# Two-layer graph network: gated edge messages, then relational means both ways

A Trainium2 kernel in raw Bass, and a series of changes to it. Each change is traced through the code, then its result is given.

The kernel runs an edge-gated message layer and then a relational layer with a forward and a backward mean over 3125 nodes, held as 25 blocks of 128, and 100000 edges, cut into 196 supertiles of 512. The Pool engine gathers table rows by indirect DMA, PE multiplies split float32r operands and sums edges into PSUM through one-hot matrices, and the Vector engine adds those sums into `acc`. The Scalar engine rounds high parts and copies projections out of the five `pslots` banks, and SP loads weights and stores projections and results. A packed window per supertile gives its first and last node block and a running count of further blocks. Hand-placed semaphores order the engines' work; for each k, `s_xoh`, `s_xagg` and `s_xadd` start with offsets of 25, 25 and 26, and the scan behind the packed counts starts at 25 to match.

## The inputs

The reference program's inputs, by name, type and shape:

~~~text
x: float32 [3125, 256]
src: int32 [100000]
dst: int32 [100000]
edge_attr_64: float32 [100000, 64]
edge_type_16: int32 [100000]
L0_gnn_W1: float32 [320, 256]
L0_gnn_b1: float32 [256]
L0_gnn_W2: float32 [256, 256]
L0_gnn_b2: float32 [256]
L0_gnn_Wg: float32 [320, 256]
L0_gnn_bg: float32 [256]
L0_gnn_gamma: float32 [256]
L0_gnn_beta: float32 [256]
L1_gnn_Wf: float32 [16, 256, 256]
L1_gnn_Wb: float32 [16, 256, 256]
L1_gnn_loop_weight: float32 [256, 256]
L1_gnn_forward_bias: float32 [256]
L1_gnn_backward_bias: float32 [256]
L1_gnn_self_bias: float32 [256]
~~~

## The kernel

This version passes the check below. Parts that the changes do not touch are left out, as marked.

~~~python
import concourse.bass as bass
from concourse import mybir
from contextlib import ExitStack
F32 = mybir.dt.float32
F32R = mybir.dt.float32r
I32 = mybir.dt.int32
ALU = mybir.AluOpType
ACT = mybir.ActivationFunctionType
AX = mybir.AxisListType
RMAX = bass.bass_isa.ReduceOp.max
P = 128
NODES, H, DE, RELS = 3125, 256, 64, 16
EDGES = 100000
NB = -(-NODES // P)
NPAD = NB * P
LAST = NODES - (NB - 1) * P
J = 4
SE = J * P
ST = -(-EDGES // SE)
COLS = ST * J
HK = H // P
AW = H + 2
NQ = RELS
EPS = 1e-5
NW = 12
XA = 10
GB = 5
TS = 4
OB = 6
SI = COLS // 8
S1 = 12
T1 = 2 * SI + NQ // 2 + 1
S2 = SI // 4 + 1
T2 = T1 + 2 * SI + 4
RG = 4
RI = P // RG
RR = COLS // RG
RP = ST // RG
GS = 4
QS = 24
RS = 12
HS = 6
RF = 8
assert ST == GS + QS * NQ // 2 and QS % GS == 0 and QS == NB - 1
assert ST % 2 == 0 and NQ % 2 == 0 and NB % 5 == 0 and (NB - 1) % OB == 0
assert ST % GS == 0 and COLS % RG == 0 and ST % RG == 0 and SI == S1 * (NQ // 2) + 2 == 2 * (S2 + QS)
assert (ST - GS) % RS == 0 and (ST - GS) % (2 * RF) == 0 and 2 * QS % RF == 0
def gnn_program(nc, x, dst_l, src_l, typ_l, ea_t, W1, b1, W2, b2, Wg, bg, gamma, beta,
                Wrel, Wl, fbias, bbias, sbias, out):
    ptab = nc.dram_tensor("ptab", (NPAD, 2 * H), F32, kind="Internal").ap()
    proj = [nc.dram_tensor(f"proj{d}", (RELS * NPAD, H), F32, kind="Internal").ap() for d in range(2)]
    sorted1 = nc.dram_tensor("sorted1", (P, COLS), F32, kind="Internal").ap()
    sorted2 = nc.dram_tensor("sorted2", (P, COLS), F32, kind="Internal").ap()
    ctx = ExitStack()
    with ctx:
        def sb(name, shape, dt=F32):
            return ctx.enter_context(nc.sbuf_tensor(name, shape, dt))
        def pb(name, shape):
            return ctx.enter_context(nc.psum_tensor(name, shape, F32))
        def sem(name):
            return ctx.enter_context(nc.semaphore(name))
        res = sb("res", [P, NB, H])
        acc = sb("acc", [P, NB, AW])
        stats = sb("stats", [P, NB, 6])
        mv = sb("mv", [P, NB, 2])
        rstd = sb("rstd", [P, NB])
        nmr = sb("nmr", [P, NB])
        inv = sb("inv", [P, NB])
        eps_t = sb("eps_t", [P, 1])
        ones_c = sb("ones_c", [P, 1])
        ws = sb("ws", [P, 2, 2, 2 * H], F32R)
        w2s = ws[:, 0, :, :].rearrange("p c (k f) -> p c k f", k=HK)
        wbs = ws[:, 1, :, :]
        bias_k = sb("bias_k", [P, 2, H], F32R)
        ones_k = sb("ones_k", [P, P], F32R)
        some = sb("some", [P, NB])
        rows_a = sb("rows_a", [P, 4 * H])
        brow, gamma_b, beta_b = rows_a[:, 0:2 * H], rows_a[:, 2 * H:3 * H], rows_a[:, 3 * H:4 * H]
        rows_b = sb("rows_b", [P, 4 * H])
        fbias_b, sbias_b = rows_b[:, 0:H], rows_b[:, H:2 * H]
# ... lines 81 to 96 left out
        gate = fa[:, 4096:6144].rearrange("p (a j f) -> p a j f", a=2, j=J)
        ea = fa[:, 8192:8192 + SE].rearrange("p (a e) -> p a e", a=2)
        dst_i, typ_i = (fa[:, n * COLS:(n + 1) * COLS].bitcast(I32) for n in range(2))
        wbraw = fa[:, 2400:2912]
        tstage = fa[:, 4096:4096 + TS * 512].rearrange("p (a f) -> p a f", a=TS)
        scr = [fa[:, 1568:1568 + COLS], fa[:, 3072:3072 + COLS]]
        w2raw = fa[:, 7232:7744]
        wtop = fa[:, 9216:10240].rearrange("p (k f) -> p k f", k=HK)
        bias_raw = fa[0:2, 6144:6144 + 2 * H].rearrange("p (d f) -> p d f", d=2)
        bias_raw2 = fa[DE:DE + 2, 6144:6144 + H].rearrange("p (d f) -> p d f", d=1)
        gbuf = [t.rearrange("p (j f) -> p j f", j=J) for t in
                [fa[:, n * J * H:(n + 1) * J * H] for n in range(GS)]
                + [rows_a[:, :], ws[:, 1, :, :].bitcast(F32).rearrange("p c f -> p (c f)"), rows_b[:, :],
                   ws[:, 0, :, :].bitcast(F32).rearrange("p c f -> p (c f)")]]
        pstage = [fa[:, 4224 + n * 512:4736 + n * 512].rearrange("p (r f) -> p r f", r=2) for n in range(5)]
        wlraw = fa[:, 7232:7744]
        src_blk = fa[:, 7232:7232 + COLS]
        wraw = fa[:, 8192:10240].rearrange("p (a k r f) -> p a k r f", a=2, k=HK, r=2)
        wred = fa[:, 6800:6800 + 2 * ST].rearrange("p (a s) -> p a s", a=2)
# ... lines 116 to 121 left out
        HALVES = (slice(0, DE), slice(DE, 2 * DE))
# ... lines 123 to 125 left out
        onehot0 = hr[:, 9248:9248 + 3 * SE].rearrange("p (a j n) -> p a j n", a=3, j=J)
        hT = hr[:, 0:12800].rearrange("p (c k n) -> p c k n", c=2, k=HK)
        wsp = hr[:, 12800:16896].rearrange("p (a c k f) -> p a c k f", a=2, c=2, k=HK)
        wtops = hr[:, 12800:14848].rearrange("p (c k f) -> p c k f", c=2, k=HK)
        hTt = hr[:, 14848:15872].rearrange("p (a c k n) -> p a c k n", a=2, c=2, k=HK)
        slot_iota, slot_base = srt[:, 0:P].bitcast(I32), srt[:, P:P + NB].bitcast(I32)
        raw2 = hr[:, 0:RS * J * AW].bitcast(F32).rearrange("p (a j f) -> p a j f", a=RS, j=J)
        onehot2 = [fa[:, c:c + 2 * SE].rearrange("p (j n) -> p j n", j=J) for c in (8192, 9216, 4224, 5248, 2064, 3096)]
        further_onehot = fa[:, 6272:6272 + SE].rearrange("p (j n) -> p j n", j=J)
        PARTS = ((1, 0), (0, 1), (0, 0))
        pu = pb("pu", [P, HK, SE])
        pg = pb("pg", [P, J, H])
        pc = pb("pc", [P, J, H])
        pa = pb("pa", [P, 2, SE])
        pslots = [pu[:, 0, :], pu[:, 1, :], pg[:, 0:2, :].rearrange("p j f -> p (j f)"),
                  pg[:, 2:4, :].rearrange("p j f -> p (j f)"), pc[:, 0:2, :].rearrange("p j f -> p (j f)")]
        pair_sums = [pu[:, :, :], pg[:, :, :].rearrange("p (a j) f -> p a (j f)", a=2), pa[:, :, :]]
        further_sums = pc[:, 0:2, :].rearrange("p j f -> p (j f)")
        iota_p, fbias_p = pc[:, 2, :], pc[:, 3, :]
# ... lines 145 to 147 left out
        s_wthi = sem("s_wthi")
        s_wtlo = sem("s_wtlo")
        s_thi = sem("s_thi")
        s_xlast = sem("s_xlast")
        s_idx = sem("s_idx")
        s_w = sem("s_w")
        s_xzero = sem("s_xzero")
        s_dve = sem("s_dve")
        s_pool = sem("s_pool")
        s_go = sem("s_go")
        s_var = [sem(f"s_var{k}") for k in range(3)]
        s_std = [sem(f"s_std{k}") for k in range(3)]
        s_norm = [sem(f"s_norm{k}") for k in range(3)]
        s_x1 = sem("s_x1")
        s_w2 = sem("s_w2")
        s_split = sem("s_split")
        s_eah = sem("s_eah")
        s_eal = sem("s_eal")
        s_ulo = sem("s_ulo")
# ... lines 167 to 194 left out
        s_msg = sem("s_msg")
        s_mhi = sem("s_mhi")
        s_mlo = sem("s_mlo")
        s_oh = [sem(f"s_oh{k}") for k in range(3)]
        s_agg = [sem(f"s_agg{k}") for k in range(3)]
        s_add = [sem(f"s_add{k}") for k in range(3)]
        s_xoh = [sem(f"s_xoh{k}") for k in range(3)]
        s_xadd = [sem(f"s_xadd{k}") for k in range(3)]
        s_ones = sem("s_ones")
        s_xagg = [sem(f"s_xagg{k}") for k in range(3)]
        s_self = sem("s_self")
        s_sb = sem("s_sb")
        s_selfadd = sem("s_selfadd")
        s_zero = [sem(f"s_zero{k}") for k in range(2)]
        s_wrel = [sem(f"s_wrel{k}") for k in range(2)]
        s_proj = sem("s_proj")
        s_pev = [sem(f"s_pev{k}") for k in range(5)]
        s_pst = [sem(f"s_pst{k}") for k in range(5)]
        s_g1 = [sem(f"s_g1_{k}") for k in range(2)]
        s_mean = sem("s_mean")
        s_final = sem("s_final")
        s_out = sem("s_out")
        block = ctx.enter_context(nc.Block())
        def past(s, n):
            return not isinstance(s, int) or s >= n
        def group(g):
            return range(GB * g, GB * (g + 1))
        def turned(k, b):
            bank = (pa[:, 0, 0:H], pa[:, 1, 0:H], pc[:, 2, :])[b % (3 if k else 2)]
            return bank.rearrange("p (k n) -> p k n", k=HK)
        def evacuate(eng, copy, q, b):
            n = b % 5
            eng.wait_ge(s_proj, NB * q + b + 1)
            if b >= 5:
                eng.wait_ge(s_pst[n], 16 * (5 * q + b // 5))
            elif past(q, 1):
                eng.wait_ge(s_pst[n], 16 * 5 * q)
            copy(pstage[n].rearrange("p r f -> p (r f)"), pslots[n]).then_inc(s_pev[n], 1)
        def supertiles(eng):
            yield 0, 0, 0
# ... lines 235 to 238 left out
        def windows_of(eng, k, s, n):
            _, words = nc.values_load_multi_w_load_instructions(
                win[k][0:1, bass.ds(s, n)], engines=(eng.engine,), min_val=0, max_val=(1 << 24) - 1,
                skip_runtime_bounds_check_because="the program packs them")
            return [(bounded(eng, w & 31), bounded(eng, (w >> 5) & 31), (w >> 10) & 0x3FFF) for w in words]
        def bounded(eng, v):
            return eng.snap(nc.s_assert_within(v, 0, NB - 1, skip_runtime_bounds_check_because="they are blocks' numbers"))
# ... lines 246 to 252 left out
        def _(sp):
            for c, (b0, b1_) in enumerate(((0, XA), (XA, NB - 1))):
                sp.dma_start(res[:, b0:b1_, :], x[b0 * P:b1_ * P, :].rearrange("(b p) f -> p b f", p=P)).then_inc(s_x[c], 16)
            sp.wait_ge(s_xzero, 1)
            sp.dma_start(res[0:LAST, NB - 1, :], x[(NB - 1) * P:NODES, :]).then_inc(s_xlast, 16)
            for t, a in ((gamma_b, gamma), (beta_b, beta), (sbias_b, sbias), (fbias_b, fbias)):
                sp.dma_start(t[:, :], a.to_broadcast([P, H])).then_inc(s_w, 16)
            for b in range(NB):
                sp.wait_ge(s_tabc, b + 1)
# ... lines 262 to 270 left out
            def load_weights(q, par):
                for kk in range(HK):
                    sp.dma_start(wraw[:, par, kk, :, :],
                                 wv[bass.ds(q, 1), :, kk, :, :].rearrange("q p r f -> (q p) r f")).then_inc(s_wrel[par], 16)
            def store_projections(q, d):
                for b in range(NB):
                    n = b % 5
                    sp.wait_ge(s_pev[n], 5 * q + b // 5 + 1)
                    sp.dma_start(pv[d][bass.ds(q - d * (NQ // 2), 1), :, b, :, :].rearrange("q p r f -> (q p) r f"),
                                 pstage[n]).then_inc(s_pst[n], 16)
            def relations(i, d, last=False):
                for u in range(2):
                    q = 2 * i + u
                    store_projections(q, d)
                    if not last:
                        sp.wait_ge(s_wlo, q + 1)
                        load_weights(q + 2, u)
# ... lines 288 to 314 left out
            for b in range(0, NB - 1, OB):
                sp.wait_ge(s_final, b + OB)
                sp.dma_start(out[b * P:(b + OB) * P, :].rearrange("(b p) f -> p b f", p=P), res[:, b:b + OB, :]).then_inc(s_out, 16)
            sp.wait_ge(s_final, NB)
            sp.dma_start(out[(NB - 1) * P:NODES, :], res[0:LAST, NB - 1, :]).then_inc(s_out, 16)
            sp.wait_ge(s_out, 16 * ((NB - 1) // OB + 1))
        @block.gpsimd
        def _(pool):
            nc.gpsimd.iota(slot_iota, pattern=[[1, P]], base=0, channel_multiplier=0)
            nc.gpsimd.iota(slot_base, pattern=[[P, NB]], base=0, channel_multiplier=0)
            nc.gpsimd.memset(ident[:, :], 0.0).then_inc(s_pool, 1)
            pool.wait_ge(s_pool, 1)
            nc.gpsimd.affine_select(out=ident[:, :], in_=ident[:, :], compare_op=ALU.not_equal, fill=1.0,
                                    base=0, pattern=[[-1, P]], channel_multiplier=1).then_inc(s_memset, 1)
            def reduce_windows(k):
                pool.wait_ge(s_wmm[k], 1)
                nc.gpsimd.partition_all_reduce(wall[k].rearrange("p a s -> p (a s)"),
                                               wred.rearrange("p a s -> p (a s)"), P, RMAX).then_inc(s_wall[k], 1)
            for k in range(3):
                for c, more in ((s_xoh[k], 0), (s_xagg[k], 0), (s_xadd[k], 1)):
                    pool.sem_inc(c, NB + more)
            reduce_windows(0)
            for k in range(TS):
                pool.wait_ge(s_tabst[k], 16 * -(-(NB - k) // TS))
            pool.wait_ge(s_idx, 48)
            nc.gpsimd.tensor_copy(slot[:, 0:2, :].rearrange("p a j -> p (a j)"), src_t[:, 0:2 * J]).then_inc(s_plan, 1)
            pool.wait_ge(s_ready, 1)
            def gather_nodes(s, n):
                if past(s, 2):
                    pool.wait_ge(s_u, s - 1)
                    pool.wait_ge(s_gsum, s - 1)
                pool.wait_ge(s_plan, s if past(s, 2) else 1)
                pool.sem_inc(s_go, 1)
                for j in range(J):
                    if j == J // 2 and past(s, 3):
                        pool.wait_ge(s_msg, s - 2)
                        pool.sem_inc(s_go, 1)
                    pool.indirect_dma_start(pbuf[:, n % 2, j, :], None, ptab[:, :],
# ... lines 353 to 360 left out
                gather_nodes(n, n)
            with pool.Fori(1, ST // GS - 1) as i:
                for n in range(GS):
                    gather_nodes(GS * i + n, n)
            for n in range(GS):
                gather_nodes(ST - GS + n, n)
            pool.wait_ge(s_zero[0], 1)
            def gather_rows(buffer, table, rows, s, landed):
                for j in range(J):
                    pool.indirect_dma_start(buffer[:, j, 0:H], None, table,
                                            bass.IndirectOffsetOnAxis(ap=rows[:, J * s + j:J * s + j + 1], axis=0)
                                            ).then_inc(landed, 16)
            for n in range(5):
                pool.wait_ge(s_pst[n], 16 * 5 * (NQ // 2))
            pool.wait_ge(s_sb, 1)
            for s in range(ST):
                if s >= RF:
                    pool.wait_ge(s_agg[1], s - RF + 2)
                if s == RF - 1:
                    pool.wait_ge(s_self, NB)
                gather_rows(gbuf[s % RF], proj[0][:, :], row_src, s, s_gath[1][s % RF])
            reduce_windows(1)
            for n in range(5):
                pool.wait_ge(s_pst[n], 16 * 5 * NQ)
            for s in range(ST):
                if s >= RS:
                    pool.wait_ge(s_agg[2], s - RS + 2)
                gather_rows(raw2[:, s % RS, :, :], proj[1][:, :], row_dst, s, s_gath[2][s % RS])
        @block.scalar
        def _(act):
            def sqrt_var(k, g, b0, b1_):
                act.wait_ge(s_var[k], g + 1)
                nc.scalar.activation(rstd[:, b0:b1_], mv[:, b0:b1_, 1], ACT.Sqrt, bias=eps_t[:, 0:1]).then_inc(s_std[k], 1)
# ... lines 394 to 402 left out
            for n, b in enumerate((b1, bg)):
                act.dma_start(brow[:, n * H:(n + 1) * H], b.to_broadcast([P, H])).then_inc(s_wt, 16)
            for t, a in ((dst_i, dst_l), (src_t, src_l), (typ_i, typ_l)):
                act.dma_start(t[:, :], a).then_inc(s_idx, 16)
            for n, w in enumerate((W1, Wg)):
                for h in range(2):
                    act.dma_start(wbraw[h * DE:(h + 1) * DE, n * H:(n + 1) * H], w[H:H + DE, :]).then_inc(s_w, 16)
            act.dma_start(w2raw.rearrange("p (k f) -> p k f", k=HK), W2.rearrange("(k p) f -> p k f", p=P)).then_inc(s_w, 16)
            for d, bias in enumerate((b2, bbias)):
                act.dma_start(bias_raw[:, d, :], bias.to_broadcast([2, H])).then_inc(s_w, 16)
            act.dma_start(bias_raw2[:, 0, :], b2.to_broadcast([2, H])).then_inc(s_w, 16)
            def table_high(b):
                act.wait_ge(s_tr[0], b + 1)
                if b >= 2:
                    act.wait_ge(s_tab, b - 1)
                nc.scalar.copy(hTt[:, b % 2, 0, :, :], pa[:, b % 2, 0:H].rearrange("p (k n) -> p k n", k=HK)).then_inc(s_thi, 1)
            act.wait_ge(s_wt, 64)
            nc.scalar.copy(wtops[:, 0, :, :], wtop).then_inc(s_wthi, 1)
            sqrt_var(0, 0, 0, XA)
            normalise(0, 0, res, ACT.Relu)
# ... lines 423 to 429 left out
            def features_high(s, par, pair):
                act.wait_ge(s_ea[par], 16 * (pair + 1))
                if past(s, 2):
                    act.wait_ge(s_u, s - 1)
                    act.wait_ge(s_g, s - 1)
                nc.scalar.copy(eas[:, par, 0, :], ea[:, par, :]).then_inc(s_eah, 1)
            def relu_high(s, par):
                act.wait_ge(s_u, s + 1)
# ... lines 438 to 442 left out
            def gates(s, par):
                act.wait_ge(s_gsum, s + 1)
                nc.scalar.activation(gate[:, par, :, :], gate[:, par, :, :], ACT.Sigmoid).then_inc(s_gate, 1)
            def messages_high(s, par):
                act.wait_ge(s_msg, s + 1)
                if past(s, 2):
                    act.wait_ge(s_add[0], s - 1)
                nc.scalar.copy(msg[:, par, 0, :, :], gate[:, par, :, :]).then_inc(s_mhi, 1)
            def l0_quad(r, first=False, last=False):
                for u in range(GS):
                    if not (last and u == GS - 1):
# ... lines 454 to 465 left out
            def transposed_high(b):
                act.wait_ge(s_tr[1], b + 1)
                nc.scalar.copy(hT[:, 0, :, b * P:(b + 1) * P], turned(1, b)).then_inc(s_hhi, 1)
            def relations(i, next_i):
                for u in range(2):
                    if next_i is True or u == 0:
                        weights_high(2 * i + u + 1, 1 - u, i + u)
                    for b in range(NB):
                        evacuate(act, nc.scalar.copy, 2 * i + u, b)
            def weights_high(q, par, half):
                act.wait_ge(s_wrel[par], 16 * HK * (half + 1))
                if past(q, 2):
                    act.wait_ge(s_proj, NB * (q - 1))
# ... lines 479 to 497 left out
                node_group(g)
            weights_high(2, 0, 1)
            for b in range(NB):
                evacuate(act, nc.scalar.copy, 1, b)
            with act.Fori(1, NQ // 4) as i:
                relations(i, True)
            with act.Fori(NQ // 4, NQ // 2 - 1) as i:
                relations(i, True)
            relations(NQ // 2 - 1, False)
            for b in range(NB):
                act.wait_ge(s_mean, b + 1)
                nc.scalar.copy(acc[:, b, :], iota[:, 0:1].to_broadcast([P, AW])).then_inc(s_zero[1], 1)
        @block.tensor
        def _(pe):
            def transposes(k, b):
                pe.wait_ge(s_h[2 * k], b + 1)
                buffers = 3 if k else 2
                if b >= buffers:
                    pe.wait_ge(s_hT[k], b - buffers + 1)
                for kk in range(HK):
                    last = nc.tensor.transpose(turned(k, b)[:, kk, :], acc[:, b, kk * P:(kk + 1) * P], ident[:, :])
                last.then_inc(s_tr[k], 1)
            def table(b):
# ... lines 521 to 527 left out
                last.then_inc(s_tab, 1)
            def own(b):
                if b >= 2:
                    pe.wait_ge(s_selfadd, b - 1)
# ... lines 532 to 539 left out
            for b in range(NB):
                if b + 1 < NB:
                    transposes(0, b + 1)
                table(b)
            pe.wait_ge(s_tabc, NB)
            pe.wait_ge(s_ready, 1)
            def core_bias(s):
                if past(s, 1):
                    pe.wait_ge(s_msg, s)
                for h, half in enumerate(HALVES):
                    nc.tensor.matmul(pc[:, 2 * h:2 * h + 2, :], ones_k[half, :], bias_k[half, 0:1, :].to_broadcast([DE, 2, H]),
                                     start=True, stop=False)
            def edge_products(s, par, pair):
                pe.wait_ge(s_eal, s + 1)
                if past(s, 1):
                    pe.wait_ge(s_gsum, s)
                for jj in range(2):
                    for n, (a, c) in enumerate(PARTS):
                        for h, half in enumerate(HALVES):
                            last = nc.tensor.matmul(pg[:, 2 * h + jj, :], eas[half, par, a, jj * P:(jj + 1) * P],
                                                    wbs[half, c, H:2 * H], start=(jj == n == 0), stop=(jj == 1 and n == 2))
                last.then_inc(s_g, 1)
                if past(s, 1):
                    pe.wait_ge(s_ulo, s)
                for kk in range(HK):
                    for n, (a, c) in enumerate(PARTS):
                        for h, half in enumerate(HALVES):
                            nc.tensor.matmul(pu[:, h, kk * SE // 2:(kk + 1) * SE // 2], wbs[half, c, kk * P:(kk + 1) * P],
                                             eas[half, par, a, :], start=(kk == n == 0), stop=False)
                if past(s, 2):
                    core_bias(s - 1)
                pe.wait_ge(s_gath[0][par], 16 * J * (pair + 1))
                for kk in range(HK):
                    for j in range(J):
                        at = kk * SE // 2 + j % 2 * P
                        last = nc.tensor.matmul(pu[:, j // 2, at:at + P], pbuf[:, par, j, kk * P:(kk + 1) * P],
                                                ident[:, :], is_transpose=True, start=False, stop=(kk == 1 and j % 2 == 1))
                last.then_inc(s_u, 1)
# ... lines 578 to 594 left out
            def sum_edges(k, s, par, rows, arrived, w):
                lo, hi, wx = w
                pe.wait_ge(s_oh[k], s + 1)
                pe.wait_ge(*arrived)
                if past(s, 2):
                    pe.wait_ge(s_add[k], s - 1)
                pe.wait_ge(s_xadd[k], wx + lo + 1)
                products(k, par, par, rows).then_inc(s_agg[k], 1)
            def sum_further(k, par, rows, w):
                lo, hi, wx = w
                with pe.If(hi > lo):
                    with pe.Fori(lo + 1, hi + 1) as b:
                        pe.wait_ge(s_xadd[k], wx + b)
                        pe.wait_ge(s_xoh[k], wx + b)
                        products(k, 1 - par, 2, rows).then_inc(s_xagg[k], 1)
            def counted(par):
                return [msg_all[:, par, 0, :, :], msg[:, par, 1, :, :]]
            def sum_messages(s, par, w):
                sum_edges(0, s, par, counted(par), (s_mlo, s + 1), w)
            def sum_messages_further(par, w):
                sum_further(0, par, counted(par), w)
            def sum_projections(k, s, n, rnd, w):
                sum_edges(k, s, n % 2, [gbuf[n]], (s_gath[k][n], 16 * J * (rnd + 1)), w)
                sum_further(k, n % 2, [gbuf[n]], w)
            def sum_backward(s, n, rnd, w):
                lo, hi, wx = w
                def products2(out, keys):
                    for j in range(J):
                        last = nc.tensor.matmul(out[:, 0:AW], keys[:, j, :], raw2[:, n, j, :], start=(j == 0), stop=(j == J - 1))
                    return last
                pe.wait_ge(s_oh[2], s + 1)
                pe.wait_ge(s_gath[2][n], 16 * J * (rnd + 1))
                if past(s, 3):
                    pe.wait_ge(s_add[2], s - 2)
                for c in range(2):
                    last = products2(pair_sums[n % 3][:, c, :], onehot2[n % HS][:, :, c * P:(c + 1) * P])
                last.then_inc(s_agg[2], 1)
                with pe.If(hi > lo + 1):
                    with pe.Fori(lo + 2, hi + 1) as b:
                        pe.wait_ge(s_xadd[2], wx + b)
                        pe.wait_ge(s_xoh[2], wx + b)
                        products2(further_sums, further_onehot).then_inc(s_xagg[2], 1)
            edge_products(0, 0, 0)
            edge_products(1, 1, 0)
# ... lines 639 to 641 left out
            pe.wait_ge(s_win[0], 1)
            def l0_pair(i, first=False):
                w = ([None] if first else []) + windows_of(pe, 0, 2 * i - 3 + first, 3 - first)
                for u in range(2):
# ... lines 646 to 657 left out
            for u in range(2):
                sum_messages(ST - 2 + u, u, w[u + 1])
                sum_messages_further(u, w[u + 1])
            def project(q, u, b, d):
                n = b % 5
                if b >= 5 or past(q, 1):
                    pe.wait_ge(s_pev[n], 5 * q + b // 5)
                if d:
                    nc.tensor.matmul(pslots[n].rearrange("p (r f) -> p r f", r=2), ones_k[:, :],
                                     bias_k[:, 1:2, :].to_broadcast([P, 2, H]), start=True, stop=False)
                for m, (a, c) in enumerate(PARTS):
                    for kk in range(HK):
                        last = nc.tensor.matmul(pslots[n], hT[:, a, kk, b * P:(b + 1) * P], wsp[:, u, c, kk, :],
                                                start=(not d and m == 0 and kk == 0), stop=(m == 2 and kk == HK - 1))
                last.then_inc(s_proj, 1)
            def forward_relations(i):
                for u in range(2):
                    pe.wait_ge(s_wlo, 2 * i + u + 1)
                    for b in range(NB):
                        project(2 * i + u, u, b, 0)
# ... lines 678 to 691 left out
            for b in range(NB):
                own(b)
            pe.wait_ge(s_selfadd, NB)
            for n, w in enumerate(windows_of(pe, 0, 0, GS)):
                sum_projections(1, n, n, 0, w)
            with pe.Fori(0, NQ // 4) as i:
                for u in range(2):
                    q = 2 * i + NQ // 2 + u
                    pe.wait_ge(s_wlo, q + 1)
                    project(q, u, 0, 1)
                    for m in range(QS):
                        project(q, u, m + 1, 1)
                        t = QS * u + m
                        if m % GS == 0:
                            w = windows_of(pe, 0, 2 * QS * i + GS + t, GS)
                        sum_projections(1, 2 * QS * i + GS + t, (GS + t) % RF, 2 * QS // RF * i + (GS + t) // RF, w[m % GS])
            pe.wait_ge(s_win[1], 1)
            w4 = windows_of(pe, 1, 0, GS)
            pe.wait_ge(s_ones, 1)
            for n, w in enumerate(w4):
                sum_backward(n, n, 0, w)
# ... lines 713 to 716 left out
        def _(dve):
            n_link = [0]
            def link(ins):
                n_link[0] += 1
                ins.then_inc(s_dve, 1)
                dve.wait_ge(s_dve, n_link[0])
# ... lines 723 to 729 left out
            def ln_scales(k, g, b0, b1_):
                dve.wait_ge(s_std[k], g + 1)
                link(nc.vector.reciprocal(rstd[:, b0:b1_], rstd[:, b0:b1_]))
                nc.vector.scalar_tensor_tensor(out=nmr[:, b0:b1_], in0=mv[:, b0:b1_, 0], scalar=-1.0, in1=rstd[:, b0:b1_],
                                               op0=ALU.mult, op1=ALU.mult).then_inc(s_norm[k], 1)
# ... lines 735 to 749 left out
            def window_extremes(k, blk):
                v = blk.rearrange("p (s j) -> p s j", j=J)
                nc.vector.tensor_reduce(wred[:, 0, :], v, AX.X, ALU.max)
                link(nc.vector.tensor_reduce(wred[:, 1, :], v, AX.X, ALU.min))
                nc.vector.tensor_scalar(wred[:, 1, :], wred[:, 1, :], -1.0, None, ALU.mult).then_inc(s_wmm[k], 1)
            def windows(k):
                dve.wait_ge(s_wall[k], 1)
                last, first_neg, extra, count = wall[k][0:1, 0, :], wall[k][0:1, 1, :], wex[k][:, 0, :], wex[k][:, 1, :]
                if k == 1:
                    link(nc.vector.tensor_scalar(first_neg, first_neg, float(2 - NB), None, ALU.max))
                    link(nc.vector.tensor_scalar(extra, first_neg, -1.0, 1.0, ALU.mult, ALU.add))
                    link(nc.vector.tensor_tensor(last, last, extra, ALU.max))
                link(nc.vector.scalar_tensor_tensor(out=extra, in0=last, scalar=float(-k), in1=first_neg, op0=ALU.add, op1=ALU.add))
                link(nc.vector.tensor_tensor_scan(count, extra, extra, float(NB), ALU.add, ALU.bypass))
                link(nc.vector.tensor_tensor(count, count, extra, ALU.subtract))
                link(nc.vector.scalar_tensor_tensor(out=count, in0=count, scalar=float(-k), in1=first_neg, op0=ALU.add, op1=ALU.add))
                link(nc.vector.scalar_tensor_tensor(out=count, in0=count, scalar=32.0, in1=last, op0=ALU.mult, op1=ALU.add))
                nc.vector.scalar_tensor_tensor(out=win[k][:, :], in0=count, scalar=32.0, in1=first_neg,
                                               op0=ALU.mult, op1=ALU.subtract).then_inc(s_win[k], 1)
# ... lines 769 to 773 left out
            def split(parts, raw):
                link(nc.vector.tensor_copy(parts[0], raw))
                nc.vector.tensor_tensor(parts[1], raw, parts[0], ALU.subtract)
            def split_row(parts, raw, row=0):
                link(nc.vector.tensor_copy(parts, raw))
                link(nc.vector.tensor_tensor(raw, raw, parts, ALU.subtract))
                link(nc.vector.tensor_scalar(parts, parts, ident[row:row + 2, row:row + 1], None, ALU.mult))
                link(nc.vector.scalar_tensor_tensor(out=parts, in0=raw, scalar=ident[row:row + 2, row + 1:row + 2], in1=parts,
                                                    op0=ALU.mult, op1=ALU.add))
# ... lines 783 to 796 left out
            def edge_tables():
                nc.vector.tensor_copy(src_f[:, :], src_t[:, :])
                link(nc.vector.tensor_copy(scr[1], typ_i))
                link(nc.vector.tensor_scalar(scr[1], scr[1], float(NPAD), None, ALU.mult))
            def edge_rows():
                nc.vector.tensor_tensor(row_src[:, :], scr[1], src_f[:, :], ALU.add)
                link(nc.vector.tensor_tensor(row_dst[:, :], scr[1], dst_f[:, :], ALU.add))
            def edge_keys():
                link(nc.vector.tensor_scalar(key_i, src_t[:, :], 4096, 16, ALU.bitwise_or, ALU.logical_shift_left))
                link(nc.vector.tensor_tensor(key_i, key_i, row_dst[:, :], ALU.bitwise_or))
# ... lines 807 to 843 left out
            def features_low(s, par):
                dve.wait_ge(s_eah, s + 1)
                nc.vector.tensor_tensor(eas[:, par, 1, :], ea[:, par, :], eas[:, par, 0, :], ALU.subtract).then_inc(s_eal, 1)
# ... lines 847 to 856 left out
            def compare(k, at, b, s, keys):
                return match_nodes((onehot0, onehot)[k][:, at, :, :], iota_p[:, 0:P] if k else iota[:, :], b, s, keys)
# ... lines 859 to 863 left out
            def messages(s, par):
                dve.wait_ge(s_core, s + 1)
                dve.wait_ge(s_gate, s + 1)
                nc.vector.tensor_tensor(gate[:, par, :, :], gate[:, par, :, :], pc[:, :, :], ALU.mult).then_inc(s_msg, 1)
# ... lines 868 to 873 left out
            def add_sums(k, s, par, keys, width, w):
                lo, hi, wx = w
                def add_block(b):
                    dve.wait_ge(s_add[k], s + 1)
                    dve.wait_ge(s_xadd[k], wx + b)
                    dve.wait_ge(s_xagg[k], wx + b)
                    t = acc[:, bass.ds(b, 1), 0:width].rearrange("p o f -> p (o f)")
                    nc.vector.tensor_tensor(t, t, pa[:, 1 - par, 0:width], ALU.add).then_inc(s_xadd[k], 1)
                with dve.If(hi > lo):
                    compare(k, 2, bounded(dve, lo + 1), s, keys).then_inc(s_xoh[k], 1)
                dve.wait_ge(s_xadd[k], wx + lo + 1)
                if past(s, 1):
                    dve.wait_ge(s_add[k], s)
                dve.wait_ge(s_agg[k], s + 1)
                t = acc[:, bass.ds(lo, 1), 0:width].rearrange("p o f -> p (o f)")
                nc.vector.tensor_tensor(t, t, pa[:, par, 0:width], ALU.add).then_inc(s_add[k], 1)
                with dve.If(hi > lo):
                    with dve.If(hi > lo + 1):
                        with dve.Fori(lo + 2, hi + 1) as b:
                            add_block(b - 1)
                            compare(k, 2, b, s, keys).then_inc(s_xoh[k], 1)
                    add_block(hi)
            def compare2(s, n, w):
# ... lines 897 to 900 left out
            def add2(s, n, w):
                lo, hi, wx = w
                first = dve.snap(nc.s_assert_within(lo, 0, NB - 2, skip_runtime_bounds_check_because="the windows are kept two blocks wide"))
                dve.wait_ge(s_xadd[2], wx + lo + 2)
                if past(s, 1):
                    dve.wait_ge(s_add[2], s)
                dve.wait_ge(s_agg[2], s + 1)
                t = acc[:, bass.ds(first, 2), :]
                nc.vector.tensor_tensor(t, t, pair_sums[n % 3][:, :, 0:AW], ALU.add).then_inc(s_add[2], 1)
                with dve.If(hi > lo + 1):
                    with dve.Fori(lo + 2, hi + 1) as b:
                        dve.wait_ge(s_xadd[2], wx + b)
                        match_nodes(further_onehot, iota_p[:, 0:P], b, s, src_f).then_inc(s_xoh[2], 1)
                        dve.wait_ge(s_add[2], s + 1)
                        dve.wait_ge(s_xagg[2], wx + b)
                        t = acc[:, bass.ds(b, 1), :].rearrange("p o f -> p (o f)")
                        nc.vector.tensor_tensor(t, t, further_sums[:, 0:AW], ALU.add).then_inc(s_xadd[2], 1)
            def add_first(s, par, w):
                lo, hi, wx = w
                dve.wait_ge(s_xadd[0], wx + lo + 1)
                if past(s, 1):
                    dve.wait_ge(s_add[0], s)
                dve.wait_ge(s_agg[0], s + 1)
                t = acc[:, bass.ds(lo, 1), 0:AW].rearrange("p o f -> p (o f)")
                nc.vector.tensor_tensor(t, t, pa[:, par, 0:AW], ALU.add).then_inc(s_add[0], 1)
                with dve.If(hi > lo):
                    compare(0, 2, bounded(dve, lo + 1), s, dst_f).then_inc(s_xoh[0], 1)
            def add_further(s, par, w):
                lo, hi, wx = w
                def add_block(b):
                    dve.wait_ge(s_add[0], s + 1)
                    dve.wait_ge(s_xadd[0], wx + b)
                    dve.wait_ge(s_xagg[0], wx + b)
                    t = acc[:, bass.ds(b, 1), 0:AW].rearrange("p o f -> p (o f)")
                    nc.vector.tensor_tensor(t, t, pa[:, 1 - par, 0:AW], ALU.add).then_inc(s_xadd[0], 1)
                with dve.If(hi > lo):
                    with dve.If(hi > lo + 1):
                        with dve.Fori(lo + 2, hi + 1) as b:
                            add_block(b - 1)
                            compare(0, 2, b, s, dst_f).then_inc(s_xoh[0], 1)
                    add_block(hi)
            def add_beta(b0, b1_):
                part = res[:, b0:b1_, :]
                link(nc.vector.tensor_tensor(part, part, beta_b[:, :].unsqueeze(1).to_broadcast([P, b1_ - b0, H]), ALU.add))
            add_beta(0, NB // 2 + 1)
            features_low(0, 0)
            features_low(1, 1)
            split([w2s[:, c, :, :].rearrange("p k f -> p (k f)") for c in range(2)], w2raw)
            split_row(bias_k[0:2, :, :], bias_raw)
            split_row(bias_k[DE:DE + 2, 0:1, :], bias_raw2, DE)
            nc.vector.memset(eps_t[:, :], EPS).then_inc(s_split, 1)
            windows(0)
            edge_keys()
            dve.wait_ge(s_win[0], 1)
            add_gathered(0, 0, 0)
            relu_low(0, 0)
            features_low(2, 0)
            add_gathered(1, 1, 0)
            relu_low(1, 1)
            messages(0, 0)
            one_hot(0, 0, 0, dst_f, windows_of(dve, 0, 0, 1)[0])
            messages_low(0, 0)
            def l0_pair(i, first=False, last=False):
                w = ([None] if first else []) + windows_of(dve, 0, 2 * i - 3 + first, 4 - first)
                for u in range(2):
# ... lines 966 to 988 left out
            add_further(ST - 1, 1, w[2])
            dve.wait_ge(s_xadd[0], w[2][2] + w[2][1] + 1)
            dve.wait_ge(s_add[0], ST)
            def inverse_degrees():
                link(nc.vector.tensor_scalar(inv[:, :], acc[:, :, H], 1.0, None, ALU.max))
                link(nc.vector.reciprocal(inv[:, :], inv[:, :]))
# ... lines 995 to 1063 left out
            def forward_relations(i):
                for u in range(2):
                    weights_low(2 * i + u + 1, 1 - u)
                    sort_relation(2 * i + u)
# ... lines 1068 to 1097 left out
            def block_of(t, b):
                return t[:, bass.ds(b, 1), 0:H].rearrange("p o f -> p (o f)")
            def mean(b, done):
                nc.vector.scalar_tensor_tensor(out=res[:, b, :], in0=acc[:, b, 0:H], scalar=inv[:, b:b + 1],
                                               in1=res[:, b, :], op0=ALU.mult, op1=ALU.add).then_inc(done, 1)
            def forward_bias(b):
                return nc.vector.scalar_tensor_tensor(out=res[:, b, :], in0=fbias_p, scalar=some[:, b:b + 1],
                                                      in1=res[:, b, :], op0=ALU.mult, op1=ALU.add)
            def backward_mean():
                inverse_degrees()
                for b in range(NB):
                    mean(b, s_final)
# ... lines 1110 to 1137 left out
            windows(1)
            dve.wait_ge(s_win[1], 1)
            for n in range(5):
                dve.wait_ge(s_pst[n], 16 * 5 * NQ)
            for n, w2 in enumerate(windows_of(dve, 1, 0, 2)):
                compare2(n, n, w2)
            add_sums(1, ST - 1, 1, dst_f, H, w)
            dve.wait_ge(s_xadd[1], w[2] + w[1] + 1)
            dve.wait_ge(s_add[1], ST)
            for b in range(NB):
                mean(b, s_mean)
            dve.wait_ge(s_mean, NB)
            for b in range(NB):
                last = forward_bias(b)
            link(last)
            nc.vector.memset(raw2[:, :, :, H:AW], 1.0).then_inc(s_ones, 1)
            dve.wait_ge(s_zero[1], NB)
            def backward(s0, n0, w, ahead):
                for m in range(len(w)):
                    if m + 4 < len(w):
                        compare2(s0 + m + 4, (n0 + m + 4) % HS, w[m + 4])
                    if m < len(w) - ahead:
                        add2(s0 + m, (n0 + m) % HS, w[m])
            for n, w2 in enumerate(windows_of(dve, 1, 2, 2)):
# ... lines 1162 to 1167 left out
            w = w[-1]
            dve.wait_ge(s_xadd[2], w[2] + w[1] + 1)
            dve.wait_ge(s_add[2], ST)
            backward_mean()
_INS = ['x', 'dst_l', 'src_l', 'typ_l', 'ea_t', 'W1', 'b1', 'W2', 'b2', 'Wg', 'bg', 'gamma', 'beta',
        'Wrel', 'Wl', 'fbias', 'bbias', 'sbias']
def kernel(**inputs):
# ... lines 1175 to 1177 left out
    def order(a, fill):
        a = np.asarray(a)
        full = np.full((ST * SE,) + a.shape[1:], fill, a.dtype)
        full[:EDGES] = a
        return full.reshape((ST, P, J) + a.shape[1:])
# ... lines 1183 to 1197 left out
    for name in _INS:
        a = np.ascontiguousarray(named[name])
        arrays["in_" + name] = a
        args.append(nc.dram_tensor("in_" + name, a.shape, mybir.dt.from_np(a.dtype), kind="ExternalInput").ap())
    args.append(nc.dram_tensor("out_0", (NODES, H), F32, kind="ExternalOutput").ap())
# ... lines 1203 to 1206 left out
~~~

## The check

Each version is built for the chip and then run in the instruction-level simulator with its race detector on. The run must end, and the outputs must be finite and agree with the reference within bounds. A version can fail by a data race (a PSUM bank conflict among them), a semaphore race, a deadlock, NaN or inf, wrong values, a read of memory that it has not written, or a refusal by the build. The simulator fills memory that was never written with NaN and refuses most reads of bytes that still belong to an earlier tile.

## Change 1, to the kernel above

~~~diff
--- before.py
+++ after.py
@@ -212,6 +212,9 @@
         s_pst = [sem(f"s_pst{k}") for k in range(5)]
         s_g1 = [sem(f"s_g1_{k}") for k in range(2)]
         s_mean = sem("s_mean")
+        s_scale = sem("s_scale")
+        s_scaled = sem("s_scaled")
+        s_fterm = sem("s_fterm")
         s_final = sem("s_final")
         s_out = sem("s_out")
         block = ctx.enter_context(nc.Block())
@@ -331,8 +334,10 @@
                 nc.gpsimd.partition_all_reduce(wall[k].rearrange("p a s -> p (a s)"),
                                                wred.rearrange("p a s -> p (a s)"), P, RMAX).then_inc(s_wall[k], 1)
             for k in range(3):
-                for c, more in ((s_xoh[k], 0), (s_xagg[k], 0), (s_xadd[k], 1)):
+                for c, more in ((s_xagg[k], 0), (s_xadd[k], 1)):
                     pool.sem_inc(c, NB + more)
+                if k < 2:
+                    pool.sem_inc(s_xoh[k], NB)
             reduce_windows(0)
             for k in range(TS):
                 pool.wait_ge(s_tabst[k], 16 * -(-(NB - k) // TS))
~~~

The change declares the semaphores `s_scale`, `s_scaled` and `s_fterm` and limits the Pool engine's opening increment of `s_xoh[k]` by `NB` to `k < 2`. Two things are to be checked: whether `s_xoh[2]` reaches `wx + b` at every wait in `sum_backward` with the increments that remain, and whether the three added semaphores fit the core's supply.

`windows(1)` starts its scan at `float(NB)`, subtracts the supertile's own `extra`, and adds `-k` and `first_neg`. So `wx` is 25 + X - 1 - `lo`, where X counts the further blocks of earlier supertiles, and at `b` = `lo + 2` the value `wx + b` is 26 + X. The Pool engine still gives 25 to `s_xagg[2]` and 26 to `s_xadd[2]`, and now nothing to `s_xoh[2]`. The Vector engine adds one per further block, so `s_xoh[2]` holds X + 1 there, 25 short.

Take the first supertile with `hi > lo + 1`, where X is 0. In `add2` the Vector engine passes `s_xadd[2]` at 26, its `match_nodes` lifts `s_xoh[2]` to 1, and it waits for `s_xagg[2]` to go from 25 to 26. PE passes `s_xadd[2]` and waits for `s_xoh[2]` at 26. The `products2` that raises `s_xagg[2]` stands behind PE's wait, and the next `match_nodes` stands behind the Vector engine's. Each holds the other.

The three new semaphores have no user in the diff, so they do not alter this circle.

Verdict: it deadlocks.

Result: the version deadlocked.

~~~text
DeadlockException: Deadlock detected!
simulate(): machine quiescent with 21 timeline(s) still parked — deadlock:
  Core 0: DVE waits for PE, PE waits for DVE.
  The program has branches, so an instruction said to be still to come may never run.
  Core 0: DVE is stuck at I-24690 (FusedRegOps, just before kernel.py:922): s_xagg2 (Sem210) is 25 and must be >= 26. PE I-13448 (Matmult, kernel.py:628) would add 1, but comes 3 instructions after I-13445, where PE is stuck; 11 more instructions would add to it.
  Core 0: PE is stuck at I-13445 (Matmult, kernel.py:628): s_xoh2 (Sem203) is 1 and must be >= 26. DVE I-22706 (TensorScalarPtr, kernel.py:866) adds 1 on each pass of its loop, and DVE is stuck in that loop at I-24690; 11 more instructions would add to it.
[cut]
~~~

## Change 2, to the kernel above

This one passes the check and is taken as given; a later change starts from it.

~~~diff
--- before.py
+++ after.py
@@ -201,6 +201,9 @@
         s_xoh = [sem(f"s_xoh{k}") for k in range(3)]
         s_xadd = [sem(f"s_xadd{k}") for k in range(3)]
         s_ones = sem("s_ones")
+        s_side = [[sem(f"s_side{c}_{e}") for e in range(2)] for c in range(2)]
+        s_list = sem("s_list")
+        s_listed = [sem(f"s_listed{e}") for e in range(2)]
         s_xagg = [sem(f"s_xagg{k}") for k in range(3)]
         s_self = sem("s_self")
         s_sb = sem("s_sb")
@@ -212,6 +215,9 @@
         s_pst = [sem(f"s_pst{k}") for k in range(5)]
         s_g1 = [sem(f"s_g1_{k}") for k in range(2)]
         s_mean = sem("s_mean")
+        s_scale = sem("s_scale")
+        s_scaled = sem("s_scaled")
+        s_fterm = sem("s_fterm")
         s_final = sem("s_final")
         s_out = sem("s_out")
         block = ctx.enter_context(nc.Block())
~~~

## Change 3, on top of change 2

This one passes the check and is taken as given; later changes start from it.

~~~diff
--- before.py
+++ after.py
@@ -201,9 +201,6 @@
         s_xoh = [sem(f"s_xoh{k}") for k in range(3)]
         s_xadd = [sem(f"s_xadd{k}") for k in range(3)]
         s_ones = sem("s_ones")
-        s_side = [[sem(f"s_side{c}_{e}") for e in range(2)] for c in range(2)]
-        s_list = sem("s_list")
-        s_listed = [sem(f"s_listed{e}") for e in range(2)]
         s_xagg = [sem(f"s_xagg{k}") for k in range(3)]
         s_self = sem("s_self")
         s_sb = sem("s_sb")
~~~

## Change 4, on top of change 3

~~~diff
--- before.py
+++ after.py
@@ -41,6 +41,7 @@
 RS = 12
 HS = 6
 RF = 8
+AHEAD = 3
 assert ST == GS + QS * NQ // 2 and QS % GS == 0 and QS == NB - 1
 assert ST % 2 == 0 and NQ % 2 == 0 and NB % 5 == 0 and (NB - 1) % OB == 0
 assert ST % GS == 0 and COLS % RG == 0 and ST % RG == 0 and SI == S1 * (NQ // 2) + 2 == 2 * (S2 + QS)
@@ -507,9 +508,15 @@
             with act.Fori(NQ // 4, NQ // 2 - 1) as i:
                 relations(i, True)
             relations(NQ // 2 - 1, False)
-            for b in range(NB):
-                act.wait_ge(s_mean, b + 1)
-                nc.scalar.copy(acc[:, b, :], iota[:, 0:1].to_broadcast([P, AW])).then_inc(s_zero[1], 1)
+            act.wait_ge(s_scale, 1)
+            for b in range(NB + 2):
+                if b < NB:
+                    if b >= 4:
+                        act.wait_ge(s_mean, b - 3)
+                    nc.scalar.activation(pslots[b % 4][:, 0:H], acc[:, b, 0:H], ACT.Copy, scale=inv[:, b:b + 1]).then_inc(s_scaled, 1)
+                if b >= 2:
+                    act.wait_ge(s_scaled, b - 1)
+                    nc.scalar.copy(acc[:, b - 2, :], iota[:, 0:1].to_broadcast([P, AW])).then_inc(s_zero[1], 1)
         @block.tensor
         def _(pe):
             def transposes(k, b):
~~~

The change makes the Scalar engine wait on `s_scale`, write blocks of `acc` scaled by `inv` into `pslots`, and zero `acc` behind `s_scaled`, and adds `AHEAD`. Two things are to be checked: whether some instruction increments `s_scale` so that `act.wait_ge(s_scale, 1)` is met, and whether each block of `acc` is zeroed only after `mean` has read it.

`s_scale` was declared in the version it starts from with no instruction that used it, and this diff adds one use, `act.wait_ge(s_scale, 1)`. The Vector engine's part is unchanged: it runs `mean(b, s_mean)` and `forward_bias(b)` and raises `s_ones`, with nothing counting on `s_scale`. The semaphore stays at 0, so the Scalar engine stops before its first scaled block. Every increment of `s_zero[1]` stands behind that wait. The Vector engine finishes 25 means and parks at `dve.wait_ge(s_zero[1], NB)`, 0 against 25. `backward_mean`, which raises `s_final`, lies beyond, so SP parks at `sp.wait_ge(s_final, b + OB)`, 0 against 6. All of this hangs on a count that nobody adds.

For `acc`, block `b - 2` is zeroed after `s_scaled` reaches `b - 1`, which the Scalar engine raises itself. At `b` = 2 no `s_mean` wait has come, so nothing puts the zeroing of block 0 after `mean(0, s_mean)` has read it. That second fault lies behind the wait that is never met, so the deadlock comes first. `AHEAD` is only a constant here.

Verdict: it deadlocks.

Result: the version deadlocked.

~~~text
DeadlockException: Deadlock detected!
simulate(): machine quiescent with 17 timeline(s) still parked — deadlock:
  core 0 I-1119: parked on SemWait { wait: SyncWait { sync_type: semaphore, id: 235, ant_name: Some("s_final"), wait_mode: sem_ge_imm, wait_value: Some(6), wait_reg: None }, receive_overhead_ns: 0 }
  core 0 I-13321: parked on SemWait { wait: SyncWait { sync_type: semaphore, id: 194, ant_name: Some("s_oh2"), wait_mode: sem_ge_imm, wait_value: Some(3), wait_reg: None }, receive_overhead_ns: 12 }
  core 0 I-22367: parked on SemWait { wait: SyncWait { sync_type: semaphore, id: 215, ant_name: Some("s_zero1"), wait_mode: sem_ge_imm, wait_value: Some(25), wait_reg: None }, receive_overhead_ns: 11 }
[cut]
~~~

## Change 5, on top of change 3

~~~diff
--- before.py
+++ after.py
@@ -41,6 +41,7 @@
 RS = 12
 HS = 6
 RF = 8
+AHEAD = 3
 assert ST == GS + QS * NQ // 2 and QS % GS == 0 and QS == NB - 1
 assert ST % 2 == 0 and NQ % 2 == 0 and NB % 5 == 0 and (NB - 1) % OB == 0
 assert ST % GS == 0 and COLS % RG == 0 and ST % RG == 0 and SI == S1 * (NQ // 2) + 2 == 2 * (S2 + QS)
@@ -507,9 +508,15 @@
             with act.Fori(NQ // 4, NQ // 2 - 1) as i:
                 relations(i, True)
             relations(NQ // 2 - 1, False)
-            for b in range(NB):
-                act.wait_ge(s_mean, b + 1)
-                nc.scalar.copy(acc[:, b, :], iota[:, 0:1].to_broadcast([P, AW])).then_inc(s_zero[1], 1)
+            act.wait_ge(s_scale, 1)
+            for b in range(NB + 2):
+                if b < NB:
+                    if b >= 4:
+                        act.wait_ge(s_mean, b - 3)
+                    nc.scalar.activation(pslots[b % 4][:, 0:H], acc[:, b, 0:H], ACT.Copy, scale=inv[:, b:b + 1]).then_inc(s_scaled, 1)
+                if b >= 2:
+                    act.wait_ge(s_scaled, b - 1)
+                    nc.scalar.copy(acc[:, b - 2, :], iota[:, 0:1].to_broadcast([P, AW])).then_inc(s_zero[1], 1)
         @block.tensor
         def _(pe):
             def transposes(k, b):
@@ -701,9 +708,11 @@
                 for u in range(2):
                     q = 2 * i + NQ // 2 + u
                     pe.wait_ge(s_wlo, q + 1)
-                    project(q, u, 0, 1)
+                    for b in range(AHEAD):
+                        project(q, u, b, 1)
                     for m in range(QS):
-                        project(q, u, m + 1, 1)
+                        if m + AHEAD < NB:
+                            project(q, u, m + AHEAD, 1)
                         t = QS * u + m
                         if m % GS == 0:
                             w = windows_of(pe, 0, 2 * QS * i + GS + t, GS)
@@ -1147,12 +1156,15 @@
             add_sums(1, ST - 1, 1, dst_f, H, w)
             dve.wait_ge(s_xadd[1], w[2] + w[1] + 1)
             dve.wait_ge(s_add[1], ST)
-            for b in range(NB):
-                mean(b, s_mean)
+            nc.vector.memset(ones_c[:, :], 1.0).then_inc(s_scale, 1)
+            for b in range(NB + 2):
+                if b < NB:
+                    forward_bias(b).then_inc(s_fterm, 1)
+                if b >= 2:
+                    dve.wait_ge(s_fterm, b - 1)
+                    dve.wait_ge(s_scaled, b - 1)
+                    nc.vector.tensor_tensor(res[:, b - 2, :], pslots[(b - 2) % 4][:, 0:H], res[:, b - 2, :], ALU.add).then_inc(s_mean, 1)
             dve.wait_ge(s_mean, NB)
-            for b in range(NB):
-                last = forward_bias(b)
-            link(last)
             nc.vector.memset(raw2[:, :, :, H:AW], 1.0).then_inc(s_ones, 1)
             dve.wait_ge(s_zero[1], NB)
             def backward(s0, n0, w, ahead):
~~~

The change runs the backward `project` calls `AHEAD` blocks early and splits the forward mean between the Scalar engine, through `pslots`, and the Vector engine. Two things are to be checked: whether `s_scale`, `s_scaled`, `s_fterm` and `s_mean` order every access to `acc`, `res` and `pslots[b % 4]`, and whether each early `project` finds its bank evacuated without a circular wait.

The memset raising `s_scale` follows the Vector engine's waits for `s_xadd[1]`, for `s_add[1]` at 196 and for each `s_pst[n]` at 16 * 5 * 16 = 1280. The forward sums are then in `acc`, and all 400 projections have left their banks. From block 4 on, the Scalar engine writes block `b` to bank `b % 4` once `s_mean` is `b - 3`, so block `b - 4` has been read. The Vector engine reads block `b - 2` once `s_scaled` and `s_fterm` are `b - 1`, so that block is scaled and its `res` term written. Zeroing `acc` block `b - 2` waits for the same `s_scaled` count. PE rewrites `pu` and `pg` after `s_ones`, behind `dve.wait_ge(s_mean, NB)`. Every access is ordered.

Each backward relation projects blocks 0 to 2, then `m + 3` for `m` from 0 to 21: 25 blocks over five banks. Each waits for `s_pev[n]` at `5 * q + b // 5`, the evacuation of that bank's previous block, already projected. `evacuate` waits for `s_proj` and `s_pst[n]`, and SP's stores for `s_pev[n]`; none waits for a later sum. `weights_high`, which precedes a relation's copies, waits for SP's loads, whose `s_wlo` count PE has already passed, and for earlier relations' projections. No circle forms.

Verdict: it passes the check.

Result: the version passed the check.

## Change 6, on top of change 3

~~~diff
--- before.py
+++ after.py
@@ -22,7 +22,7 @@
 AW = H + 2
 NQ = RELS
 EPS = 1e-5
-NW = 12
+NW = 14
 XA = 10
 GB = 5
 TS = 4
@@ -41,6 +41,7 @@
 RS = 12
 HS = 6
 RF = 8
+AHEAD = 3
 assert ST == GS + QS * NQ // 2 and QS % GS == 0 and QS == NB - 1
 assert ST % 2 == 0 and NQ % 2 == 0 and NB % 5 == 0 and (NB - 1) % OB == 0
 assert ST % GS == 0 and COLS % RG == 0 and ST % RG == 0 and SI == S1 * (NQ // 2) + 2 == 2 * (S2 + QS)
@@ -103,7 +104,8 @@
         w2raw = fa[:, 7232:7744]
         wtop = fa[:, 9216:10240].rearrange("p (k f) -> p k f", k=HK)
         bias_raw = fa[0:2, 6144:6144 + 2 * H].rearrange("p (d f) -> p d f", d=2)
-        bias_raw2 = fa[DE:DE + 2, 6144:6144 + H].rearrange("p (d f) -> p d f", d=1)
+        QUARTERS = [slice(P // J * j, P // J * (j + 1)) for j in range(J)]
+        bias_raw2 = [fa[q.start:q.start + 2, 6144:6144 + H].rearrange("p (d f) -> p d f", d=1) for q in QUARTERS[1:]]
         gbuf = [t.rearrange("p (j f) -> p j f", j=J) for t in
                 [fa[:, n * J * H:(n + 1) * J * H] for n in range(GS)]
                 + [rows_a[:, :], ws[:, 1, :, :].bitcast(F32).rearrange("p c f -> p (c f)"), rows_b[:, :],
@@ -413,7 +415,8 @@
             act.dma_start(w2raw.rearrange("p (k f) -> p k f", k=HK), W2.rearrange("(k p) f -> p k f", p=P)).then_inc(s_w, 16)
             for d, bias in enumerate((b2, bbias)):
                 act.dma_start(bias_raw[:, d, :], bias.to_broadcast([2, H])).then_inc(s_w, 16)
-            act.dma_start(bias_raw2[:, 0, :], b2.to_broadcast([2, H])).then_inc(s_w, 16)
+            for t in bias_raw2:
+                act.dma_start(t[:, 0, :], b2.to_broadcast([2, H])).then_inc(s_w, 16)
             def table_high(b):
                 act.wait_ge(s_tr[0], b + 1)
                 if b >= 2:
@@ -507,9 +510,15 @@
             with act.Fori(NQ // 4, NQ // 2 - 1) as i:
                 relations(i, True)
             relations(NQ // 2 - 1, False)
-            for b in range(NB):
-                act.wait_ge(s_mean, b + 1)
-                nc.scalar.copy(acc[:, b, :], iota[:, 0:1].to_broadcast([P, AW])).then_inc(s_zero[1], 1)
+            act.wait_ge(s_scale, 1)
+            for b in range(NB + 2):
+                if b < NB:
+                    if b >= 4:
+                        act.wait_ge(s_mean, b - 3)
+                    nc.scalar.activation(pslots[b % 4][:, 0:H], acc[:, b, 0:H], ACT.Copy, scale=inv[:, b:b + 1]).then_inc(s_scaled, 1)
+                if b >= 2:
+                    act.wait_ge(s_scaled, b - 1)
+                    nc.scalar.copy(acc[:, b - 2, :], iota[:, 0:1].to_broadcast([P, AW])).then_inc(s_zero[1], 1)
         @block.tensor
         def _(pe):
             def transposes(k, b):
@@ -549,9 +558,8 @@
             def core_bias(s):
                 if past(s, 1):
                     pe.wait_ge(s_msg, s)
-                for h, half in enumerate(HALVES):
-                    nc.tensor.matmul(pc[:, 2 * h:2 * h + 2, :], ones_k[half, :], bias_k[half, 0:1, :].to_broadcast([DE, 2, H]),
-                                     start=True, stop=False)
+                for j, quarter in enumerate(QUARTERS):
+                    nc.tensor.matmul(pc[:, j, :], ones_k[quarter, :], bias_k[quarter, 0, :], start=(j % 2 == 0), stop=False)
             def edge_products(s, par, pair):
                 pe.wait_ge(s_eal, s + 1)
                 if past(s, 1):
@@ -701,9 +709,11 @@
                 for u in range(2):
                     q = 2 * i + NQ // 2 + u
                     pe.wait_ge(s_wlo, q + 1)
-                    project(q, u, 0, 1)
+                    for b in range(AHEAD):
+                        project(q, u, b, 1)
                     for m in range(QS):
-                        project(q, u, m + 1, 1)
+                        if m + AHEAD < NB:
+                            project(q, u, m + AHEAD, 1)
                         t = QS * u + m
                         if m % GS == 0:
                             w = windows_of(pe, 0, 2 * QS * i + GS + t, GS)
@@ -950,7 +960,9 @@
             features_low(1, 1)
             split([w2s[:, c, :, :].rearrange("p k f -> p (k f)") for c in range(2)], w2raw)
             split_row(bias_k[0:2, :, :], bias_raw)
-            split_row(bias_k[DE:DE + 2, 0:1, :], bias_raw2, DE)
+            for n, quarter in enumerate(QUARTERS[1:]):
+                row = quarter.start
+                split_row(bias_k[row:row + 2, 0:1, :], bias_raw2[n], row)
             nc.vector.memset(eps_t[:, :], EPS).then_inc(s_split, 1)
             windows(0)
             edge_keys()
@@ -1147,12 +1159,15 @@
             add_sums(1, ST - 1, 1, dst_f, H, w)
             dve.wait_ge(s_xadd[1], w[2] + w[1] + 1)
             dve.wait_ge(s_add[1], ST)
-            for b in range(NB):
-                mean(b, s_mean)
+            nc.vector.memset(ones_c[:, :], 1.0).then_inc(s_scale, 1)
+            for b in range(NB + 2):
+                if b < NB:
+                    forward_bias(b).then_inc(s_fterm, 1)
+                if b >= 2:
+                    dve.wait_ge(s_fterm, b - 1)
+                    dve.wait_ge(s_scaled, b - 1)
+                    nc.vector.tensor_tensor(res[:, b - 2, :], pslots[(b - 2) % 4][:, 0:H], res[:, b - 2, :], ALU.add).then_inc(s_mean, 1)
             dve.wait_ge(s_mean, NB)
-            for b in range(NB):
-                last = forward_bias(b)
-            link(last)
             nc.vector.memset(raw2[:, :, :, H:AW], 1.0).then_inc(s_ones, 1)
             dve.wait_ge(s_zero[1], NB)
             def backward(s0, n0, w, ahead):
~~~

The change loads the message bias into four row quarters for `core_bias`, raises `NW`, runs `project` `AHEAD` blocks early and splits the forward mean between two engines. Two things are to be checked: whether the `core_bias` matmuls of two `QUARTERS` sharing a bank of `pc` never write it at once, and whether `s_scaled`, `s_fterm` and `s_mean` order all uses of `pslots[b % 4]`.

`QUARTERS` cuts the 128 rows into four slices of 32. In `core_bias` the matmul of `j` = 0 takes rows 0 to 31 and writes `pc[:, 0, :]`; that of `j` = 1 takes rows 32 to 63 and writes `pc[:, 1, :]`, with no wait between them. Each output is 256 fp32 columns, 1 KiB, on all 128 partitions, so the two share one 2 KiB bank. Their stationary operands, alike in size, start at partitions 0 and 32, which makes them different row tiles of one tiling mode, and such tiles run concurrently. In the version it starts from, each of `HALVES` filled a bank of its own. The Trainium skill (PSUM — Partial Sum Buffer) says that row tiles cannot access one bank together, and gives error 1004 at four or more columns. The first pair already writes one bank unordered, a fault on a chip too.

For `pslots[b % 4]`, a write of block `b` from 4 on waits for `s_mean` at `b - 3`, a read of block `b - 2` for `s_scaled` and `s_fterm` at `b - 1`. That part is ordered, and it lies long after `core_bias`.

Verdict: it fails with a data race.

Result: the version failed with a data race.

~~~text
PsumBankConflict: PSUM bank conflict (core 0): PE WRITE(pc) and the earlier PE WRITE(pc) both use PSUM bank 4, partitions 0-31, and nothing orders them: the earlier instruction is PE instruction #265 and engine PE is only synchronized with PE instructions through #232. PSUM collision: two Tensor Engine matmuls from different row tiles (stationary operands at SBUF partitions 0 and 32, tiling mode 32x128) write the same PSUM bank quadrant (partitions 0-127 and 0-127) without ordering. The PE array runs different row tiles of one tiling mode concurrently; on trn2 this is NRT error 1004 (PSUM_COLLISION) at 4 or more fp32 columns per matmul and silently wrong sums at 1-2 columns. Order the two with a semaphore wait, or put them on different banks. (neuron-cc's scheduler fences such pairs, in a pass concourse does not run; Tile serializes the accesses to each PSUM bank.)
[cut]
~~~
